# A change to a kernel

A Trainium2 kernel in raw Bass. Each change is traced through the code before it is run; then its result is given, and at the end why.

## The inputs

From the reference program:

~~~python
kernel_name = 'mk_metaformer_d1_conv_nchw256_r4_142b62'
_drawn_inputs = setup_inputs
def setup_inputs(seed: int=0):
    np.random.seed(seed)
    _w = jnp.asarray
    def _rec_inputs():
        import jax
        import jax.numpy as jnp
        _gk = jax.random.key(seed)
        x = -0.0003929 + 0.9999 * jax.random.normal(jax.random.fold_in(_gk, 1), (16, 64, 32, 32), jnp.float32)
        return x
    x = _rec_inputs()
    def _L0_conv_setup():
        import jax, jax.numpy as jnp
        import numpy as np
        from jax import lax
        DN = ('NCHW', 'OHWI', 'NCHW')
        key = jax.random.key(seed)
        k1, k2 = jax.random.split(key)
        N, C_IN, H, W, C_OUT, K = (16, 64, 32, 32, 64, 3)
        x = jax.random.normal(k1, (N, C_IN, H, W), dtype=jnp.float32)
        stdv = 1.0 / np.sqrt(C_IN * K * K)
        weight = jax.random.uniform(k2, (C_OUT, K, K, C_IN), dtype=jnp.float32, minval=-stdv, maxval=stdv)
        return {'x': x, 'weight': weight}
    _L0_conv_all = _L0_conv_setup()
    _L0_conv_in = {k: v for k, v in _L0_conv_all.items() if k in ('weight',)}
    del _L0_conv_all
    def _L0_ffn_setup():
        import math
        import jax, jax.numpy as jnp
        import numpy as np
        CAPACITY_FACTOR = 1.25
        TOP_K = 2
        LN_EPS = 1e-05
        def _layer_norm(x, gamma, beta):
            mu = jnp.mean(x, axis=-1, keepdims=True)
            var = jnp.var(x, axis=-1, keepdims=True)
            return (x - mu) * jax.lax.rsqrt(var + LN_EPS) * gamma + beta
        key = jax.random.key(seed)
        ks = jax.random.split(key, 4)
        B, S, D, F, E = (8, 1024, 64, 128, 8)
        x = jax.random.normal(ks[0], (B, S, D), dtype=jnp.float32)
        Wr = jax.random.normal(ks[1], (D, E), dtype=jnp.float32) / np.sqrt(D)
        br = jnp.zeros((E,), jnp.float32)
        W1 = jax.random.normal(ks[2], (E, D, F), dtype=jnp.float32) / np.sqrt(D)
        b1 = jnp.zeros((E, F), jnp.float32)
        W2 = jax.random.normal(ks[3], (E, F, D), dtype=jnp.float32) / np.sqrt(F)
        b2 = jnp.zeros((E, D), jnp.float32)
        gamma = jnp.ones((D,), jnp.float32)
        beta = jnp.zeros((D,), jnp.float32)
        return {'x': x, 'Wr': Wr, 'br': br, 'W1': W1, 'b1': b1, 'W2': W2, 'b2': b2, 'gamma': gamma, 'beta': beta}
    _L0_ffn_all = _L0_ffn_setup()
    _L0_ffn_in = {k: v for k, v in _L0_ffn_all.items() if k in ('Wr', 'br', 'W1', 'b1', 'W2', 'b2', 'gamma', 'beta')}
    del _L0_ffn_all
    return {'x': x, 'L0_conv_weight': _L0_conv_in['weight'], 'L0_ffn_Wr': _L0_ffn_in['Wr'], 'L0_ffn_br': _L0_ffn_in['br'], 'L0_ffn_W1': _L0_ffn_in['W1'], 'L0_ffn_b1': _L0_ffn_in['b1'], 'L0_ffn_W2': _L0_ffn_in['W2'], 'L0_ffn_b2': _L0_ffn_in['b2'], 'L0_ffn_gamma': _L0_ffn_in['gamma'], 'L0_ffn_beta': _L0_ffn_in['beta']}
def setup_inputs(seed=0):
    import zlib
    import numpy as np
    out = dict(_drawn_inputs(seed))
    spreads = {'L0_ffn_br': (0.0, 0.1),
     'L0_ffn_b1': (0.0, 0.8),
     'L0_ffn_b2': (0.0, 0.8),
     'L0_ffn_gamma': (1.0, 0.6),
     'L0_ffn_beta': (0.0, 0.8)}
    factors = {'L0_ffn_Wr': 8.0}
    for name, (base, spread) in spreads.items():
        noise = np.random.default_rng([zlib.crc32(name.encode()), seed]).standard_normal(out[name].shape)
        drawn = base * np.exp(spread * noise) if base else spread * noise
        out[name] = jnp.asarray(drawn.astype(out[name].dtype))
    for name, factor in factors.items():
        out[name] = (out[name] * factor).astype(out[name].dtype)
    return out
~~~

## The kernel

This version passes the check below. Parts that the changes do not touch are left out, as marked.

~~~python
from contextlib import ExitStack
import numpy as np
import concourse.bass as bass
from concourse import mybir
N_IMG, CH, H, W = 16, 64, 32, 32
TOK = H * W
PAIRS = N_IMG // 2
EXPERTS, FFN = 8, 128
HALF = TOK // 2
ROWS_HALF = H // 2
PW = W + 2
PADDED = (H + 2) * PW
REGIONS = 2 * PADDED
QUARTER = TOK // 4
EPS_LN = 1e-5
CAPACITY = float(-(-N_IMG * TOK * 5 // (4 * EXPERTS)))
RSTD_SCALE = 128.0
C_CENTER, C_SUM, C_IOTA8, C_PART, C_EYE, C_ONES = 0, 128, 160, 168, 169, 185
C_LOAD = C_ONES + 128
C_EPS = C_LOAD + 16
C_ID32 = C_EPS + 1
C32 = C_ID32 + 128
C_NEGMEAN, C_SPREAD, C_ID16 = 0, 128, 640
C16 = C_ID16 + 64
GROUP = [(0, 1), (2, 3), (4, 5), (6, 7)]
GROUPS = len(GROUP)
GROUP += [(PAIRS + p,) for p in range(PAIRS)]
GROUP_OF = {n: g for g, members in enumerate(GROUP) for n in members}
ROOTED = tuple(range(GROUPS)) + (GROUPS + PAIRS - 1,)
SQ_SLOTS = 3
SQ_HALVES = (PAIRS - 1, 2 * PAIRS - 1)
SPREAD_BANK = (5, 5, 5, 0, 5, 2, 5, 2)
ASIDE = 3
DVE_EDGES = 3
FILL_START, FILL_CONV, FILL_SPREAD, FILL_ROUTE, FILL_LAST = 7, 4, (17, 3), (8, 3, 6, 1), (6, 12)
MAGIC = float(0x5F3759DF)
ZERO_OF = [0, 1, 1, 1, 2, 2, 2, 2]
def tokens_ready(p):
    return p + 1 - (p > ASIDE)
def squares_done(n, h):
    return n + 1 + sum(m < n for m in SQ_HALVES) + (n in SQ_HALVES and h == 1)
def constants():
# ... lines 43 to 56 left out
    for j in range(4):
        for b in (0, 1):
            for part in (0, 2):
                d[32 * j + part + b, C_SPREAD + 128 * j + 64 * b:C_SPREAD + 128 * j + 64 * b + 64] = 1 / RSTD_SCALE
    d[0:64, C_ID16:C_ID16 + 64] = np.eye(64)
    return c, d
def metaformer(nc, x, conv_w, Wr, br, W1, b1, W2, b2, gamma, beta, const32, const16, out):
    F32, F16, I32, F8 = mybir.dt.float32, mybir.dt.float16, mybir.dt.int32, mybir.dt.float8e4
    ALU, ACT, AX = mybir.AluOpType, mybir.ActivationFunctionType, mybir.AxisListType
    LO, HI = slice(0, 64), slice(64, 128)
    IMG = (LO, HI)
    x_pairs = x.rearrange("(q b) c h w -> q (b c) (h w)", b=2)
    out_pairs = out.rearrange("(q b) c h w -> q (b c) (h w)", b=2)
    with ExitStack() as ctx:
        def sb(name, shape, dt=F32):
            return ctx.enter_context(nc.sbuf_tensor(name, shape, dt))
        def sem(name):
            return ctx.enter_context(nc.semaphore(name))
# ... lines 75 to 88 left out
        rstd_s = sb("rstd_s", [128, 16, 32], F16)
        rstd_t = sb("rstd_t", [128, 2, HALF], F16)
        c32 = sb("c32", [128, C32])
        c16 = sb("c16", [128, C16], F16)
        cw = sb("cw", [64, 3, 3, 64])
        cws = sb("cws", [64, 3, 3, 64], F16)
# ... lines 95 to 130 left out
        ps = ctx.enter_context(nc.psum_tensor("ps", [128, 8, 512], F32))
# ... lines 132 to 136 left out
        picks_ps = (ps[:, 5, 0:32], ps[:, 6, 0:32])
        b1_ps = ps[:, 4, 0:32]
        b2_ps = ps[:, 7, 112:112 + PAIRS]
        hid_ps = (ps[:, 0:2, :], ps[:, 2:4, :])
        y_ps = ps[:, 5:7, :]
        sum_ps = {(PAIRS - 2, 0): ps[:, 5, :], (PAIRS - 2, 1): ps[:, 6, :], (PAIRS - 1, 0): ps[:, 7, :]}
        def out_spread_ps(p, h):
            return ps[:, 4 + 3 * (1 - h), :] if p < PAIRS - 2 else ps[:, 2 * (PAIRS - 1 - p) + h, :]
        s_x0 = [sem(f"x_half_loaded{h}") for h in range(2)]
        s_x = [sem(f"x_loaded{p}") for p in range(PAIRS)]
        s_c32 = sem("const32_loaded")
        s_c16c = sem("const16_loaded")
        s_id32 = sem("identity_loaded")
        s_cw = sem("conv_weights_loaded")
        s_w1 = sem("w1_loaded")
        s_w2 = sem("w2_loaded")
        s_w = sem("weights_loaded")
        s_zero = sem("zeroed")
        s_zero_v = sem("rstd_columns_zeroed")
        s_cw_sign = sem("conv_weight_signs")
        s_cw_prep = sem("conv_weight_steps")
        s_cw_ord = sem("conv_weights_ordered")
        s_cw_tr = sem("conv_weights_turned")
        s_cw_done = sem("conv_weights_ready")
        s_w1s_act = sem("w1_selected_by_act")
        s_w1s = [sem(f"w1_selected{p}") for p in range(PAIRS)]
        s_w2c = sem("w2_steps")
        s_cen = sem("centred")
        s_sign0 = sem("first_signs_done")
        s_sign = sem("signs_done")
        s_keep = sem("centred_kept")
        s_edge = sem("edge_products")
        s_prod0 = sem("first_products_done")
        s_prod = sem("products_done")
        s_stack = [sem(f"stacked{b}") for b in range(3)]
        s_conv = sem("conv_done")
        s_c16 = sem("conv16_done")
        s_cc = sem("conv_centred")
        s_xc = sem("residual_centred")
        s_sq = sem("squares_done")
        s_var = sem("variances_done")
        s_vt = sem("variances_turned")
        s_newton = sem("rstd_steps")
        s_root = sem("deviation_roots")
        s_high = sem("rstd_high_part")
        s_rt = sem("rstd_rows")
        s_sp = sem("rstd_spread")
        s_u = sem("tokens_done")
        s_ublk = sem("token_sums")
        s_route_pe = sem("route_products")
        s_route = {n: sem(n) for n in (
            "logits", "shift1", "weights1", "relief", "scaled", "shift2", "shift3", "top", "inverse",
            "diagonals", "offsets", "picks", "hot", "dense", "biases")}
        s_route_act = sem("route_scalar_steps")
        s_res = [sem(f"residual_done{p}") for p in range(PAIRS)]
        s_w2s = sem("w2_selected")
        s_up = sem("up_projected")
        s_gelu = sem("hidden_done")
        s_down = sem("down_projected")
        s_z = sem("mixture_centred")
        s_zr = sem("normalised")
        s_sp2 = sem("rstd_spread2")
        s_o = sem("output_done")
        s_dev = sem("deviation_kept")
        s_u_pool = sem("tokens_done_by_pool")
        s_usum = sem("tokens_summed")
        s_sum = sem("output_summed")
        s_beta = sem("beta_added")
        s_o_act = sem("output_copied")
        s_out = sem("output_stored")
        block = ctx.enter_context(nc.Block())
        def padded(ap):
            return ap.rearrange("q (r c) -> q r c", c=PW)
        def rows_of(p, region, h=None, shift=0):
            r0, r1 = (0, H) if h is None else (h * ROWS_HALF, (h + 1) * ROWS_HALF)
            grid = padded(signs[:, p, region * PADDED:(region + 1) * PADDED])
            return grid[:, 1 + r0:1 + r1, 1 + shift:1 + shift + W], edge[:, p % 2, r0:r1, :]
        def edge_product(engine, p, h=None):
            left, products = rows_of(p, 0, h, -1)
            right, _ = rows_of(p, 0, h, 1)
            return engine.tensor_tensor(out=products, in0=left, in1=right, op=ALU.mult)
        def sign_product(engine, p, h=None):
            middle, edges = rows_of(p, 0, h)
            products, _ = rows_of(p, 1, h)
            return engine.tensor_tensor(out=products, in0=edges, in1=middle, op=ALU.mult, saturate=False)
        @block.sync
        def _(sp):
            for h in range(2):
                at = slice(h * HALF, (h + 1) * HALF)
                sp.dma_start(xs[:, 0, at], x_pairs[0][:, at]).then_inc(s_x0[h], 16)
            for p in range(1, 4):
                sp.dma_start(xs[:, p, :], x_pairs[p]).then_inc(s_x[p], 16)
            def load_x(p):
                sp.dma_start(xs[:, p, :], x_pairs[p]).then_inc(s_x[p], 16)
            def load_weights(p):
# ... lines 232 to 248 left out
            def stack_signs(p, b):
                shifted = signs[IMG[b], p, 1:PADDED].rearrange("q (o n) -> q o n", o=1)\
                    .broadcast_to([64, 2, PADDED - 1])
                dst = stack[IMG[1 - b], p % 3, b, :].rearrange("q (o n) -> q o n", o=2)[:, :, 0:PADDED - 1]
                sp.dma_start(dst, shifted).then_inc(s_stack[p % 3], 16)
            def stack_own(p, b, regions):
                at = slice(PADDED * regions[0], PADDED * (regions[-1] + 1))
                sp.dma_start(stack[IMG[b], p % 3, b, at], signs[IMG[b], p, at]).then_inc(s_stack[p % 3], 16)
            def stack_pair(p):
# ... lines 258 to 277 left out
            def select_w1(p):
                for k in range(2):
                    for b in range(2):
                        col = k * 16 + b * PAIRS + p
                        e = sp.value_load(offs[0:1, 1, col:col + 1], min_val=0, max_val=(EXPERTS - 1) * CH)
                        sp.dma_start(w1sel[IMG[b], k, p, :],
                                     W1.rearrange("e d f -> (e d) f")[bass.ds(e, CH), :]).then_inc(s_w1s[p], 16)
# ... lines 285 to 290 left out
            def store_half(p, h):
                at = slice(h * HALF, (h + 1) * HALF)
                sp.dma_start(out_pairs[p][:, at], xs[:, p, at]).then_inc(s_out, 16)
            sp.wait_ge(s_o_act, 1)
# ... lines 295 to 303 left out
        def _(pe):
            def centre(p, h):
# ... lines 306 to 317 left out
                nc.tensor.matmul(cen_ps[p][h], c32[:, C_CENTER:C_CENTER + 128],
                                 xs[:, p, h * HALF:(h + 1) * HALF], start=True, stop=True).then_inc(s_cen, 1)
            def turn_conv_weights():
                pe.wait_ge(s_cw_ord, 6)
                pe.wait_ge(s_c16c, 16)
                tr = early_ps[:, 0:384].bitcast(F16).rearrange("q (n o) -> q n o", o=64)
                n = 0
                for b in range(2):
                    for r in range(3):
                        for h in range(2):
                            mm = nc.tensor.transpose(tr[:, n, :], cwo[:, b, r, h, :, :].rearrange("o t i -> o (t i)"),
                                                     c16[0:64, C_ID16:C_ID16 + 64])
                            n += 1
                mm.then_inc(s_cw_tr, 1)
            def convolve(p, halves=(0, 1)):
                if 0 in halves:
# ... lines 334 to 336 left out
                for h in halves:
# ... lines 338 to 341 left out
                    for r in range(3):
                        for t in range(2):
                            for b in range(2):
                                rows = padded(stack[:, p % 3, b, t * PADDED:(t + 1) * PADDED])
                                at = ROWS_HALF * h + r
                                mm = nc.tensor.matmul(conv_ps[p][IMG[b], h, :], cwT[:, b, r, t, :],
                                                      rows[:, at:at + ROWS_HALF, t:t + W],
                                                      start=(r == 0 and t == 0), stop=(r == 2 and t == 1),
                                                      skip_group_check=True)
                    mm.then_inc(s_conv, 1)
            def centre_conv(p, h):
                pe.wait_ge(s_c16, 2 * p + h + 1)
                nc.tensor.matmul(conv_ps[p][:, h, :], c16[:, C_NEGMEAN:C_NEGMEAN + 128],
                                 conv16[:, p, h * HALF:(h + 1) * HALF], start=False, stop=True,
                                 skip_group_check=True).then_inc(s_cc, 1)
            def variances(g):
                pairs = len(GROUP[g])
                if g == 0:
                    pe.wait_ge(s_keep, 4)
                else:
                    pe.wait_ge(s_vt, g)
                if GROUPS < g < GROUPS + PAIRS - 1:
                    pe.wait_ge(s_zr, 2 * (g - GROUPS))
                run = pairs * QUARTER
                for j in range(4):
                    n, at = GROUP[g][j * run // TOK], j * run % TOK
                    pe.wait_ge(s_sq, squares_done(n, at // HALF))
                    runs = sq[:, n % SQ_SLOTS, at:at + run]
                    mm = nc.tensor.matmul(var_ps[32 * j:32 * j + 32, 0:run], c32[:, C_SUM:C_SUM + 32],
                                          runs, start=True, stop=True)
                mm.then_inc(s_var, 1)
            def spread(p):
                g = GROUP_OF[p]
                if p == GROUP[g][0]:
                    pe.wait_ge(s_rt, g + 1)
                if p == 0:
                    pe.wait_ge(s_keep, 2)
                elif p == 3:
                    pe.wait_ge(s_keep, PAIRS)
                elif p == 5:
                    pe.wait_ge(s_xc, 2 * (PAIRS - 1))
                else:
                    before = max(q for q in range(p) if SPREAD_BANK[q] == SPREAD_BANK[p])
                    pe.wait_ge(s_u, tokens_ready(before))
                for h in range(2):
                    if len(GROUP[g]) == 1:
                        for j in range(2):
                            q = 2 * h + j
                            mm = nc.tensor.matmul(spread_ps[p][:, h, j * QUARTER:(j + 1) * QUARTER],
                                                  c16[:, C_SPREAD + 128 * q:C_SPREAD + 128 * (q + 1)],
                                                  rstd_t[:, g % 2, 0:QUARTER], start=True, stop=True)
                    else:
                        q = 2 * (p - GROUP[g][0]) + h
                        mm = nc.tensor.matmul(spread_ps[p][:, h, :],
                                              c16[:, C_SPREAD + 128 * q:C_SPREAD + 128 * (q + 1)],
                                              rstd_t[:, g % 2, :], start=True, stop=True)
                mm.then_inc(s_sp, 1)
            def fill(n, bank=4):
                for i in range(n):
                    nc.tensor.matmul(ps[:, bank, :], zeros[:, 0:128], zeros[:], start=True, stop=True)
            pe.wait_ge(s_zero_v, 1)
            fill(FILL_START)
            for p in range(4):
                for h in range(2):
                    centre(p, h)
                if p == 0:
                    turn_conv_weights()
            fill(FILL_CONV, 2)
            for p in range(4):
                convolve(p)
                centre(p + 4, 0)
                centre_conv(p, 0)
                centre_conv(p, 1)
                centre(p + 4, 1)
                if p == 2:
                    variances(0)
                elif p == 3:
                    spread(0)
            convolve(4, (0,))
            spread(1)
            convolve(4, (1,))
            centre_conv(4, 0)
            variances(1)
            centre_conv(4, 1)
            convolve(5)
            centre_conv(5, 0)
            centre_conv(5, 1)
            convolve(6, (0,))
            variances(2)
            spread(2)
            spread(3)
            convolve(6, (1,))
            centre_conv(6, 0)
            convolve(7, (0,))
            centre_conv(6, 1)
            convolve(7, (1,))
            centre_conv(7, 0)
            centre_conv(7, 1)
            spread(4)
            spread(5)
            variances(3)
            fill(FILL_SPREAD[0], 0)
            spread(6)
# ... lines 445 to 449 left out
            nc.tensor.matmul(early_ps[0:N_IMG, 0:8], ublk[:].rearrange("q b n -> q (b n)"), wr[:],
                             start=True, stop=True).then_inc(s_route_pe, 1)
            fill(FILL_ROUTE[1], 0)
            pe.wait_ge(s_route["weights1"], 1)
            nc.tensor.matmul(early_ps[0:N_IMG, 8:16], c32[0:N_IMG, C_LOAD:C_LOAD + N_IMG], weight[:, 0, :],
                             start=True, stop=True).then_inc(s_route_pe, 1)
            fill(FILL_ROUTE[2], 0)
            def picks_everywhere(i):
                pe.wait_ge(s_route["diagonals"], 2 - i)
                nc.tensor.matmul(picks_ps[i], c32[0:N_IMG, C_ONES:C_ONES + 128],
                                 diag[:, i, :, :].rearrange("q k n -> q (k n)"), start=True,
                                 stop=True).then_inc(s_route_pe, 1)
            picks_everywhere(1)
            fill(FILL_ROUTE[3], 0)
            def chosen_b1():
                pe.wait_ge(s_route["hot"], 1)
                nc.tensor.matmul(b1_ps, b1f[:], hot[:], start=True, stop=True).then_inc(s_route_pe, 1)
            def chosen_b2():
                pe.wait_ge(s_w2c, 2 * (EXPERTS + 1))
                pe.wait_ge(s_route["dense"], 2)
                for b in range(2):
                    mm = nc.tensor.matmul(b2_ps[IMG[b], :], b2f[:], wden[:, 0, b * PAIRS:(b + 1) * PAIRS],
                                          start=True, stop=True)
                mm.then_inc(s_route_pe, 1)
            def up(p, k):
                n = 2 * p + k
                if p == 0:
                    pe.wait_ge(s_w1s_act, 2 * k + 2)
                elif k == 0:
                    pe.wait_ge(s_w1s[p], 64)
                for h in range(2):
                    if n >= 1:
                        pe.wait_ge(s_gelu, 4 * (n - 1) + 2 * h + 2)
                    for b in range(2):
                        mm = nc.tensor.matmul(hid_ps[b][:, h, :], w1sel[IMG[b], k, p, :],
                                              us[IMG[b], p, h * HALF:(h + 1) * HALF], start=True, stop=True)
                    mm.then_inc(s_up, 1)
            def down(p, k, halves=(0, 1)):
                if 0 in halves:
                    pe.wait_ge(s_w2s, 4 * p + 2 * k + 2)
                    if k == 0 and p >= 1:
                        pe.wait_ge(s_z, p)
                for h in halves:
                    pe.wait_ge(s_gelu, 4 * (2 * p + k) + 2 * h + 2)
                    for b in range(2):
                        mm = nc.tensor.matmul(y_ps[IMG[b], h, :], w2sel[:, k, b, p, :],
                                              hid[:, k, b, h * HALF:(h + 1) * HALF],
                                              start=(k == 0), stop=(k == 1), skip_group_check=True)
                    mm.then_inc(s_down, 1)
            def spread_out(p, h):
                if h == 0:
                    pe.wait_ge(s_rt, GROUPS + p + 1)
                if p == 0 and h == 0:
                    pe.wait_ge(s_route["biases"], 2)
                if h == 0 and 1 <= p < PAIRS - 2:
                    pe.wait_ge(s_zr, 2 * p - 1)
                to = out_spread_ps(p, h)
                for j in range(2):
                    q = 2 * h + j
                    mm = nc.tensor.matmul(to[:, j * QUARTER:(j + 1) * QUARTER],
                                          c16[:, C_SPREAD + 128 * q:C_SPREAD + 128 * (q + 1)],
                                          rstd_t[:, (GROUPS + p) % 2, 0:QUARTER],
                                          start=True, stop=True)
                mm.then_inc(s_sp2, 1)
            def add_input(p, h):
                if (p, h) == (PAIRS - 2, 0):
                    pe.wait_ge(s_id32, 16)
                    pe.wait_ge(s_z, PAIRS + 1)
                pe.wait_ge(s_beta, p - (PAIRS - 2) + 1)
                nc.tensor.matmul(sum_ps[p, h], c32[:, C_ID32:C_ID32 + 128], xs[:, p, h * HALF:(h + 1) * HALF],
                                 start=True, stop=False, skip_group_check=True)
            def add_normalised(p, h):
                pe.wait_ge(s_zr, 2 * p + h + 1)
                nc.tensor.matmul(sum_ps[p, h], c32[:, C_ID32:C_ID32 + 128], us[:, p, h * HALF:(h + 1) * HALF],
                                 start=False, stop=True, skip_group_check=True).then_inc(s_sum, 1)
            chosen_b1()
            last = PAIRS - 1
            for p in range(PAIRS):
                up(p, 0)
                if p == 0:
                    picks_everywhere(0)
                    chosen_b2()
                else:
                    down(p - 1, 1)
                up(p, 1)
                if p >= 2:
                    spread_out(p - 2, 0)
                    spread_out(p - 2, 1)
                if p < last:
                    down(p, 0)
                if 1 <= p < last:
                    variances(GROUPS + p - 1)
            down(last, 0, (0,))
            variances(GROUPS + last - 1)
            down(last, 0, (1,))
            down(last, 1)
            fill(FILL_LAST[0], 0)
            variances(GROUPS + last)
            for h in range(2):
                spread_out(last - 1, h)
            add_input(last - 1, 0)
            add_input(last - 1, 1)
            add_input(last, 0)
            for h in range(2):
                spread_out(last, h)
            add_normalised(last - 1, 0)
            add_normalised(last - 1, 1)
            add_normalised(last, 0)
        @block.scalar
        def _(act):
            act.dma_start(c32[:, 0:C_ID32], const32[:, 0:C_ID32]).then_inc(s_c32, 16)
            act.dma_start(cw[:], conv_w).then_inc(s_cw, 16)
            act.dma_start(c16[:], const16).then_inc(s_c16c, 16)
            nc.scalar.preload_act_table(ACT.Sqrt)
            act.wait_ge(s_cw, 16)
            nc.scalar.activation(cws[:], cw[:], ACT.Sign).then_inc(s_cw_sign, 1)
            def centred_parts(p):
                if p != 3:
                    at = (0, 1) if p != 1 else (5, 6)
                    return [(slice(0, H), slice(0, TOK), ps[:, at[0]:at[1] + 1, :].rearrange("q h n -> q (h n)"))]
                return [(slice(h * ROWS_HALF, (h + 1) * ROWS_HALF), slice(h * HALF, (h + 1) * HALF), cen_ps[p][h])
                        for h in range(2)]
            def signs_of(p):
                act.wait_ge(s_zero, 1 + ZERO_OF[p])
                grid = padded(signs[:, p, 0:PADDED])[:, 1:1 + H, 1:1 + W]
                if p == 0:
                    for h in range(2):
                        act.wait_ge(s_cen, h + 1)
                        nc.scalar.activation(grid[:, h * ROWS_HALF:(h + 1) * ROWS_HALF, :],
                                             cen_ps[p][h].rearrange("q (r c) -> q r c", c=W), ACT.Sign,
                                             saturate=False).then_inc(s_sign0, 1)
                else:
                    act.wait_ge(s_cen, 2 * p + 2)
                    for rows, cols, centred in centred_parts(p):
                        sign = nc.scalar.activation(grid[:, rows, :], centred.rearrange("q (r c) -> q r c", c=W),
                                                    ACT.Sign, saturate=False)
                    sign.then_inc(s_sign, 1)
                for rows, cols, centred in centred_parts(p):
                    keep = nc.scalar.activation(us[:, p, cols], centred, ACT.Copy)
                keep.then_inc(s_keep, 1)
            def keep_conv(p, halves=(0, 1)):
                for h in halves:
                    act.wait_ge(s_conv, 2 * p + h + 1)
                    nc.scalar.activation(conv16[:, p, h * HALF:(h + 1) * HALF], conv_ps[p][:, h, :],
                                         ACT.Copy).then_inc(s_c16, 1)
            def square(n, h=None):
                if n < PAIRS:
                    act.wait_ge(s_xc, 2 * n + 2 - (h == 0))
                else:
                    act.wait_ge(s_z, n - PAIRS + (h or 0) + 1)
                if n >= SQ_SLOTS and not h:
                    act.wait_ge(s_var, GROUP_OF[n - SQ_SLOTS] + 1)
                at = slice(0, TOK) if h is None else slice(h * HALF, (h + 1) * HALF)
                nc.scalar.activation(sq[:, n % SQ_SLOTS, at], us[:, n % PAIRS, at], ACT.Square).then_inc(s_sq, 1)
            def keep_deviation():
                act.wait_ge(s_sp, ASIDE + 1)
                act.wait_ge(s_prod, PAIRS - 1)
                nc.scalar.activation(dev, spread_ps[ASIDE].rearrange("q h n -> q (h n)"), ACT.Copy)\
                    .then_inc(s_dev, 1)
            def root(g):
                run = len(GROUP[g]) * QUARTER
                act.wait_ge(s_vt, g + 1)
                nc.scalar.activation(deviation[:, 0:run // 32, :],
                                     var_t[:, 0:run].rearrange("q (a c) -> q a c", c=32)[:, :, 0:2], ACT.Sqrt,
                                     bias=c32[:, C_EPS:C_EPS + 1], scale=RSTD_SCALE ** -2).then_inc(s_root, 1)
            for p in range(4):
                signs_of(p)
            keep_conv(0)
            signs_of(4)
            square(0)
            keep_conv(1)
            signs_of(5)
            keep_conv(2, (0,))
            square(1)
            keep_conv(2, (1,))
            signs_of(6)
            root(0)
            square(2)
            keep_conv(3)
            signs_of(7)
            square(3)
            keep_conv(4)
            square(4)
            root(1)
            keep_conv(5)
            square(5)
            keep_conv(6, (0,))
            root(2)
            keep_deviation()
            keep_conv(6, (1,))
            keep_conv(7)
            square(6)
            for h in range(2):
                square(7, h)
            act.wait_ge(s_u_pool, 1)
            nc.scalar.activation(dev, us[:, ASIDE, :], ACT.Copy, accum_out=usum[:, ASIDE:ASIDE + 1]).then_inc(s_usum, 1)
            def centre_expert_weights():
                act.wait_ge(s_w2, 32)
                for e in range(EXPERTS):
                    nc.scalar.activation(w2j[:, e, :], w2f[:, e, :], ACT.Copy, scale=-1.0 / CH,
                                         accum_out=w2m[:, e:e + 1]).then_inc(s_w2c, 1)
                nc.scalar.activation(b2j[:], b2f[:], ACT.Copy, scale=-1.0 / CH, accum_out=b2m[:]).then_inc(s_w2c, 1)
                act.wait_ge(s_w2c, EXPERTS + 1)
                for e in range(EXPERTS):
                    nc.scalar.activation(w2f[:, e, :], w2f[:, e, :], ACT.Identity,
                                         bias=w2m[:, e:e + 1]).then_inc(s_w2c, 1)
                nc.scalar.activation(b2f[:], b2f[:], ACT.Identity, bias=b2m[:]).then_inc(s_w2c, 1)
# ... lines 657 to 659 left out
            for n, (source, result, shift) in enumerate(((logit[:, 0, :], expo[:, 0, :], neg_top[:, 0:1]),
                                                         (logit[:, 1, :], expo[:, 1, :], neg_top[:, 1:2]),
                                                         (top_shifted[:], top_exp[:], 0.0))):
                act.wait_ge(s_route[f"shift{n + 1}"], 1)
                nc.scalar.activation(result, source, ACT.Exp, bias=shift,
                                     accum_out=total[:, n:n + 1]).then_inc(s_route_act, 1)
            nc.scalar.activation(warm[:], c32[:, C_ONES:C_ONES + 1], ACT.Gelu)
            act.wait_ge(s_w1, 32)
            act.wait_ge(s_route["offsets"], 1)
            for k in range(2):
                for b in range(2):
                    col = k * 16 + b * PAIRS
                    e = act.value_load(offs[0:1, 0, col:col + 1], min_val=0, max_val=(EXPERTS - 1) * FFN)
                    nc.scalar.activation(w1sel[IMG[b], k, 0, :],
                                         w1f[:].rearrange("q e f -> q (e f)")[IMG[b], bass.ds(e, FFN)],
                                         ACT.Copy).then_inc(s_w1s_act, 1)
            def gelu(p, k, h):
                for b in range(2):
                    act.wait_ge(s_up, 2 * (2 * p + k) + h + 1)
                    if p == 0 and k == 0 and h == 0:
                        act.wait_ge(s_route["biases"], 1)
                    if p >= 1:
                        act.wait_ge(s_down, 4 * (p - 1) + 2 * k + h + 1)
                    col = k * 16 + b * PAIRS + p
                    nc.scalar.activation(hid[:, k, b, h * HALF:(h + 1) * HALF], hid_ps[b][:, h, :], ACT.Gelu,
                                         bias=b1sel[:, col:col + 1]).then_inc(s_gelu, 1)
            for p in range(PAIRS):
# ... lines 687 to 692 left out
                if p >= PAIRS - 2:
                    act.wait_ge(s_res[p], 16)
                    nc.scalar.activation(xs[:, p, :], xs[:, p, :], ACT.Identity, bias=bet[:]).then_inc(s_beta, 1)
            nc.scalar.preload_act_table(ACT.Sqrt)
            for h in range(2):
                square(2 * PAIRS - 1, h)
            root(GROUPS + PAIRS - 1)
            for n, (p, h) in enumerate(((PAIRS - 2, 0), (PAIRS - 2, 1), (PAIRS - 1, 0))):
                act.wait_ge(s_sum, n + 1)
                nc.scalar.activation(xs[:, p, h * HALF:(h + 1) * HALF], sum_ps[p, h], ACT.Copy).then_inc(s_o_act, 1)
        @block.gpsimd
        def _(pool):
# ... lines 705 to 709 left out
            def product(p):
                if p > DVE_EDGES:
                    pool.wait_ge(s_sign, p)
                    pool.wait_ge(s_prod, p - 2)
                    edge_product(nc.gpsimd, p).then_inc(s_edge, 1)
                pool.wait_ge(s_edge, p + 2)
                sign_product(nc.gpsimd, p).then_inc(s_prod, 1)
            def keep_residual(p):
                pool.wait_ge(s_c16, 2 * p + 2)
                pool.dma_start(xs[:, p, :], conv16[:, p, :], accum_op=ALU.add).then_inc(s_res[p], 16)
# ... lines 720 to 722 left out
            pool.wait_ge(s_dev, 1)
            nc.gpsimd.tensor_tensor(out=us[:, ASIDE, :], in0=us[:, ASIDE, :], in1=dev,
                                    op=ALU.mult).then_inc(s_u_pool, 1)
            table = w2f[:].rearrange("q e d -> q (e d)")
            def select_w2(p):
                for k in range(2):
                    for b in range(2):
                        col = k * 16 + b * PAIRS + p
                        e = pool.value_load(offs[0:1, 1, col:col + 1], min_val=0, max_val=(EXPERTS - 1) * CH)
                        nc.gpsimd.tensor_tensor(out=w2sel[:, k, b, p, :], in0=table[:, bass.ds(e, CH)],
                                                in1=picks[:, k, b * PAIRS + p:b * PAIRS + p + 1].broadcast_to([128, CH]),
                                                op=ALU.mult).then_inc(s_w2s, 1)
# ... lines 735 to 741 left out
        def _(dve):
# ... lines 743 to 745 left out
            def edges(p):
                dve.wait_ge(s_sign, p)
                if p == 2:
                    dve.wait_ge(s_prod0, 2)
                elif p > 2:
                    dve.wait_ge(s_prod, p - 2)
                edge_product(nc.vector, p).then_inc(s_edge, 1)
# ... lines 753 to 759 left out
                                               op0=ALU.mult, op1=ALU.mult).then_inc(s_cw_ord, 1)
                nc.vector.tensor_scalar(cwo[:, 0, :, 0, :, :], cws[:, :, 0:2, :], 0.5, None, ALU.mult).then_inc(s_cw_ord, 1)
                for t in range(2):
                    i = nc.vector.tensor_scalar(cwo[:, 1, :, 0, t, :], cws[:, :, 1 - t, :], 0.5, None, ALU.mult)
                    if t == 1:
                        i.then_inc(s_cw_ord, 1)
                nc.vector.tensor_scalar(cwo[:, 0, :, 1, 1, :], cws[:, :, 2, :], 0.5, None, ALU.mult).then_inc(s_cw_ord, 1)
                nc.vector.tensor_scalar(cwo[:, 1, :, 1, 0, :], cws[:, :, 2, :], 0.5, None, ALU.mult).then_inc(s_cw_ord, 1)
            steps = [0]
            def step(i):
                steps[0] += 1
                i.then_inc(s_newton, 1)
                dve.wait_ge(s_newton, steps[0])
            def views(g):
                return (stat[:, i, 0:8 * len(GROUP[g]), :] for i in range(4))
            def estimate(g):
                V, run = nc.vector, len(GROUP[g]) * QUARTER
                v, y, a, b = views(g)
                dve.wait_ge(s_var, g + 1)
                V.transpose(var_t[:, 0:run], var_ps[:, 0:run]).then_inc(s_vt, 1)
                dve.wait_ge(s_vt, g + 1)
                step(V.tensor_scalar(v, var_t[:, 0:run].rearrange("q (a c) -> q a c", c=32)[:, :, 0:2],
                                     RSTD_SCALE ** -2, EPS_LN * RSTD_SCALE ** -2, ALU.mult, ALU.add))
                if g in ROOTED:
                    return
                step(V.tensor_scalar(y.bitcast(I32), v.bitcast(I32), -0.5, MAGIC, ALU.mult, ALU.add))
                step(V.tensor_tensor(out=a, in0=y, in1=y, op=ALU.mult))
                step(V.tensor_tensor(out=a, in0=a, in1=v, op=ALU.mult))
                step(V.tensor_scalar(b, a, 0.375, -1.25, ALU.mult, ALU.add))
                step(V.tensor_tensor(out=b, in0=b, in1=a, op=ALU.mult))
                step(V.scalar_tensor_tensor(out=y, in0=b, scalar=1.875, in1=y, op0=ALU.add, op1=ALU.mult))
            def refine(g):
                V, n = nc.vector, 8 * len(GROUP[g])
                v, y, a, b = views(g)
                if g in ROOTED:
                    dve.wait_ge(s_root, ROOTED.index(g) + 1)
                    step(V.reciprocal(y, deviation[:, 0:n, :]))
                step(V.tensor_tensor(out=a, in0=y, in1=y, op=ALU.mult))
                step(V.scalar_tensor_tensor(out=a, in0=a, scalar=-0.5, in1=v, op0=ALU.mult, op1=ALU.mult))
                if g == 0:
                    dve.wait_ge(s_zero_v, 2)
                V.scalar_tensor_tensor(out=rstd_s[:, 0:n, 0:2], in0=a, scalar=1.5, in1=y, op0=ALU.add,
                                       op1=ALU.mult).then_inc(s_high, 1)
                step(V.scalar_tensor_tensor(out=b, in0=a, scalar=1.5, in1=y, op0=ALU.add, op1=ALU.mult))
                dve.wait_ge(s_high, g + 1)
                step(V.tensor_tensor(out=rstd_s[:, 0:n, 2:4], in0=b, in1=rstd_s[:, 0:n, 0:2], op=ALU.subtract))
                if 2 <= g <= GROUPS + 1:
                    dve.wait_ge(s_sp, GROUP[g - 2][-1] + 1)
                elif g > GROUPS + 1:
                    dve.wait_ge(s_sp2, 2 * (g - 1 - GROUPS))
                V.transpose(rstd_t[:, g % 2, 0:32 * n],
                            rstd_s[:, 0:n, :].rearrange("q a c -> q (a c)")).then_inc(s_rt, 1)
            def inverse_deviations(g):
                estimate(g)
                refine(g)
            def residual(p):
                for h in range(2):
                    half = us[:, p, h * HALF:(h + 1) * HALF]
                    dve.wait_ge(s_cc, 2 * p + h + 1)
                    nc.vector.tensor_tensor(out=half, in0=half, in1=conv_ps[p][:, h, :], op=ALU.add).then_inc(s_xc, 1)
            def tokens(p):
                dve.wait_ge(s_sp, p + 1)
                nc.vector.scalar_tensor_tensor(out=us[:, p, :], in0=us[:, p, :], scalar=1.0,
                                               in1=spread_ps[p].rearrange("q h n -> q (h n)"), op0=ALU.mult, op1=ALU.mult,
                                               accum_out=usum[:, p:p + 1]).then_inc(s_u, 1)
            order_conv_weights()
            for h in range(2):
                dve.wait_ge(s_sign0, h + 1)
                edge_product(nc.vector, 0, h).then_inc(s_edge, 1)
                dve.wait_ge(s_edge, h + 1)
                sign_product(nc.vector, 0, h).then_inc(s_prod0, 1)
            dve.wait_ge(s_cw_tr, 1)
            nc.vector.tensor_copy(cwT[:].rearrange("q b r t o -> q (b r t o)"),
                                  early_ps[:, 0:384].bitcast(F16)).then_inc(s_cw_done, 1)
            for p in range(1, DVE_EDGES + 1):
                edges(p)
            for p in range(4):
                residual(p)
                if p == 2:
                    inverse_deviations(0)
            tokens(0)
            tokens(1)
            residual(4)
            estimate(1)
            residual(5)
            refine(1)
            estimate(2)
            tokens(2)
            residual(6)
            refine(2)
            residual(7)
            tokens(4)
            inverse_deviations(3)
            for p in range(5, PAIRS):
                tokens(p)
            dve.wait_ge(s_u, PAIRS - 1)
            dve.wait_ge(s_usum, 1)
            dve.wait_ge(s_ublk, 1)
            nc.vector.tensor_copy(ublk[LO, 0, :], usum[LO, :]).then_inc(s_ublk, 1)
            nc.vector.tensor_copy(ublk[HI, 1, :], usum[HI, :]).then_inc(s_ublk, 1)
            V = nc.vector
            def then(name, i, value=1):
                i.then_inc(s_route[name], 1)
                dve.wait_ge(s_route[name], value)
            dve.wait_ge(s_route_pe, 1)
            then("logits", V.scalar_tensor_tensor(out=logit[:, 0, :], in0=early_ps[0:16, 0:8], scalar=1.0 / TOK,
                                                  in1=brs[:], op0=ALU.mult, op1=ALU.add))
            V.tensor_reduce(neg_top[:, 0:1], logit[:, 0, :], AX.X, ALU.max, negate=True).then_inc(s_route["shift1"], 1)
            dve.wait_ge(s_route_act, 1)
            then("inverse", V.reciprocal(inverse[:, 0:1], total[:, 0:1]), 1)
# ... lines 870 to 873 left out
            then("scaled", V.scalar_tensor_tensor(out=logit[:, 1, :], in0=relief[:], scalar=1.0, in1=weight[:, 0, :],
                                                  op0=ALU.min, op1=ALU.mult))
            V.tensor_reduce(neg_top[:, 1:2], logit[:, 1, :], AX.X, ALU.max, negate=True).then_inc(s_route["shift2"], 1)
            dve.wait_ge(s_route_act, 2)
            V.max(top8[:], expo[:, 1, :]).then_inc(s_route["top"], 1)
# ... lines 879 to 902 left out
            V.tensor_copy(b1sel[:], b1_ps).then_inc(s_route["biases"], 1)
# ... lines 904 to 910 left out
            then("biases", V.tensor_copy(b2sel[:], b2_ps), 2)
            last = PAIRS - 1
            def mixture(p, h=None):
                at = slice(0, TOK) if h is None else slice(h * HALF, (h + 1) * HALF)
                dve.wait_ge(s_down, 4 * p + 4 - (h == 0))
                nc.vector.scalar_tensor_tensor(out=us[:, p, at], in0=y_ps.rearrange("q h n -> q (h n)")[:, at],
                                               scalar=b2sel[:, p:p + 1], in1=us[:, p, at],
                                               op0=ALU.add, op1=ALU.add).then_inc(s_z, 1)
            def normalise(p, h):
                dve.wait_ge(s_sp2, 2 * p + h + 1)
                half = us[:, p, h * HALF:(h + 1) * HALF]
                spread = out_spread_ps(p, h)
                nc.vector.scalar_tensor_tensor(out=half, in0=half, scalar=gam[:], in1=spread,
                                               op0=ALU.mult, op1=ALU.mult).then_inc(s_zr, 1)
            def output(p, h=None):
                at = slice(0, TOK) if h is None else slice(h * HALF, (h + 1) * HALF)
                dve.wait_ge(s_zr, 2 * p + 2)
                dve.wait_ge(s_res[p], 16)
                if p < last:
                    nc.vector.scalar_tensor_tensor(out=xs[:, p, at], in0=us[:, p, at], scalar=bet[:],
                                                   in1=xs[:, p, at], op0=ALU.add, op1=ALU.add).then_inc(s_o, 1)
                else:
                    dve.wait_ge(s_beta, 2)
                    nc.vector.tensor_tensor(out=xs[:, p, at], in0=us[:, p, at], in1=xs[:, p, at],
                                            op=ALU.add).then_inc(s_o, 1)
            for p in range(PAIRS):
# ... lines 937 to 942 left out
                if 1 <= p < last:
                    inverse_deviations(GROUPS + p - 1)
            estimate(GROUPS + last - 1)
            for h in range(2):
                mixture(last, h)
            refine(GROUPS + last - 1)
            estimate(GROUPS + last)
            refine(GROUPS + last)
            for h in range(2):
                normalise(last - 1, h)
# ... lines 953 to 955 left out
_INS = ["x", "L0_conv_weight", "L0_ffn_Wr", "L0_ffn_br", "L0_ffn_W1", "L0_ffn_b1", "L0_ffn_W2", "L0_ffn_b2",
        "L0_ffn_gamma", "L0_ffn_beta"]
def kernel(**inputs):
# ... lines 959 to 962 left out
    arrays, args = {}, []
    c32, c16 = constants()
    for name, a in [(n, np.ascontiguousarray(inputs[n])) for n in _INS] + [("const32", c32), ("const16", c16)]:
        arrays[f"in_{name}"] = a
        args.append(nc.dram_tensor(f"in_{name}", a.shape, _mybir.dt.from_np(a.dtype), kind="ExternalInput").ap())
    args.append(nc.dram_tensor("out_0", (N_IMG, CH, H, W), _mybir.dt.float32, kind="ExternalOutput").ap())
# ... lines 969 to 971 left out
~~~

## The check

Each version is built for the chip and then run in the instruction-level simulator with its race detector on. The run must end, and the outputs must be finite and agree with the reference within bounds. A version can fail by a data race, a semaphore race, a deadlock, NaN or inf, wrong values, a read of memory that it has not written, or a refusal by the build. The simulator fills memory that was never written with NaN and refuses most reads of bytes that still belong to an earlier tile. The race detector takes semaphore waits and drains, with what follows from them, as order. Queue order serves between TensorE's matmuls and transposes, except in the row-tile case below; on another engine it does not order a compute instruction's write after an earlier compute instruction's read, whatever the distance. It also counts as data races, when nothing orders them, two engines on one PSUM bank and 32-partition quadrant, reads included; two matmuls from different row tiles of one tiling mode into one bank and quadrant; and two Pool instructions in which different Q7 cores both read or both write the same 16 partitions, the cores being counted from each operand's start partition. A wait on an engine's compute instruction covers its earlier compute instructions. Most reads of SBUF or PSUM bytes last written under another tensor's name are refused, padding included.

## Change 1, to the kernel above

~~~diff
--- before.py
+++ after.py
@@ -387,14 +387,16 @@
                     if len(GROUP[g]) == 1:
                         for j in range(2):
                             q = 2 * h + j
+                            rows = slice(32 * q, 32 * q + 32)
                             mm = nc.tensor.matmul(spread_ps[p][:, h, j * QUARTER:(j + 1) * QUARTER],
-                                                  c16[:, C_SPREAD + 128 * q:C_SPREAD + 128 * (q + 1)],
-                                                  rstd_t[:, g % 2, 0:QUARTER], start=True, stop=True)
+                                                  c16[rows, C_SPREAD + 128 * q:C_SPREAD + 128 * (q + 1)],
+                                                  rstd_t[rows, g % 2, 0:QUARTER], start=True, stop=True)
                     else:
                         q = 2 * (p - GROUP[g][0]) + h
+                        rows = slice(32 * q, 32 * q + 32)
                         mm = nc.tensor.matmul(spread_ps[p][:, h, :],
-                                              c16[:, C_SPREAD + 128 * q:C_SPREAD + 128 * (q + 1)],
-                                              rstd_t[:, g % 2, :], start=True, stop=True)
+                                              c16[rows, C_SPREAD + 128 * q:C_SPREAD + 128 * (q + 1)],
+                                              rstd_t[rows, g % 2, :], start=True, stop=True)
                 mm.then_inc(s_sp, 1)
             def fill(n, bank=4):
                 for i in range(n):
@@ -506,9 +508,10 @@
                 to = out_spread_ps(p, h)
                 for j in range(2):
                     q = 2 * h + j
+                    rows = slice(32 * q, 32 * q + 32)
                     mm = nc.tensor.matmul(to[:, j * QUARTER:(j + 1) * QUARTER],
-                                          c16[:, C_SPREAD + 128 * q:C_SPREAD + 128 * (q + 1)],
-                                          rstd_t[:, (GROUPS + p) % 2, 0:QUARTER],
+                                          c16[rows, C_SPREAD + 128 * q:C_SPREAD + 128 * (q + 1)],
+                                          rstd_t[rows, (GROUPS + p) % 2, 0:QUARTER],
                                           start=True, stop=True)
                 mm.then_inc(s_sp2, 1)
             def add_input(p, h):
~~~

### Trace

1. The diff, hunk by hunk.
 - Hunk 1a, `spread`, branch `len(GROUP[g]) == 1`: both operands shrink from 128 partitions to `rows = slice(32 * q, 32 * q + 32)`. The output slice of `spread_ps[p]`, the flags and `s_sp` are unchanged.
 - Hunk 1b, `spread`, branch for two-pair groups: the same restriction with `q = 2 * (p - GROUP[g][0]) + h`, output one whole half `spread_ps[p][:, h, :]`.
 - Hunk 2, `spread_out`: the same restriction with `q = 2 * h + j`, output `to[:, j * QUARTER:(j + 1) * QUARTER]`, then `s_sp2`.
 - No semaphore, wait, bank or buffer changes. The contraction K goes from 128 to 32, and the operands' start partition becomes 0, 32, 64 or 96.

2. Are the sums still right? `constants` is left out in part, but the printed loop writes `d[32 * j + part + b, C_SPREAD + 128 * j + 64 * b:...]` for `part` in (0, 2) and b in (0, 1). Column block j is filled by that loop only in rows 32j to 32j+3. For q = 3 these are rows 96 to 99, inside `slice(96, 128)`. For q = 0 they are rows 0 to 3, inside `slice(0, 32)`. The dropped rows contribute nothing by the printed fill, so arithmetic gives no reason for wrong values.

3. Are the operands written before they are read? `c16` is loaded whole by `act.dma_start(c16[:], const16)`. `rstd_t[:, g % 2, 0:32 * n]` is written on all 128 partitions by `V.transpose(...)` with `s_rt`. With n = 8 that is 256 columns, which is QUARTER; with n = 16 it is 512. The strips are subsets of what was read before, and the `s_rt` waits in `spread` and `spread_out` remain. Nothing unwritten is read.

4. Is a K=32 matmul starting at partition 96 legal? Both operands of each matmul share the same `rows`, so their row positions agree. The Trainium skill's TensorE page allows tile positions at 0/32/64/96, the row coming from where the two SBUF operands start. The outputs start at partition 0 with 128 columns of the stationary operand, so the column tile is 0. By the printed facts the operands are legal.

5. Which branches run? `GROUP` starts with (0,1), (2,3), (4,5), (6,7), then singles numbered 8 to 15. `spread(p)` runs for p = 0..7, with `GROUP_OF[p]` in 0..3, each of length 2. So hunk 1a never executes, and hunk 1b serves every `spread`. `spread_out` serves the eight singles.

6. Hunk 1b: do two row tiles meet in one bank? `spread(0)`: g = 0, h = 0 gives q = 0, rows 0:32; h = 1 gives q = 1, rows 32:64. `spread_ps` is defined on a left-out line, but the halves are indexed by h and each is 512 fp32 columns, a full 2 KiB, so each h is its own bank. Within one `spread` the two row tiles go to different banks.
 - Between calls: `spread(1)` uses q = 2, 3, and `SPREAD_BANK` gives it 5 as it gave p = 0. It first executes `pe.wait_ge(s_u, tokens_ready(before))`, with before = 0 and value 1. `tokens(0)` increments `s_u` only after `dve.wait_ge(s_sp, p + 1)`, so the earlier writes have completed.
 - Middle trip, p = 4: before = 2, so `s_u >= 3`. In the DVE order `tokens` 0, 1, 2, 4, the third is `tokens(2)`; the bank is drained.
 - Last, p = 7: SPREAD_BANK 2, before = 5, `tokens_ready(5)` = 5. The DVE order 0, 1, 2, 4, 5 makes `tokens(5)` the fifth. Closed.
 - p = 3 and p = 5 are first users of their entries and wait on `s_keep` and `s_xc`; no earlier 32-row strip shares those banks.

7. Hunk 2: the same question for `spread_out(0, 0)`. `out_spread_ps(0, 0)` is `ps[:, 4 + 3 * (1 - h), :]` = `ps[:, 7, :]`, a single bank.
 - j = 0: q = 0, operands on partitions 0:32, row tile 0, output bank 7 columns 0:256, all 128 partitions.
 - j = 1: q = 1, operands on partitions 32:64, row tile 32, output bank 7 columns 256:512, all 128 partitions.
 These are two matmuls in the same 32-row mode, from different row tiles, into bank 7 in all four quadrants. The columns are disjoint, but the unit that matters is bank and quadrant.

8. Does anything order those two? Between them stand only the Python loop lines; `mm.then_inc(s_sp2, 1)` is attached once, after the loop. No wait, drain or other instruction separates j = 0 from j = 1. Queue order on TensorE does not serve across row tiles of one tiling mode in one bank and quadrant. The Trainium skill's PSUM page says that different row tiles cannot access the same bank at the same time and that software must synchronise them; it reports a collision error for four or more fp32 columns per matmul, and each one here writes 256. The passing version used all 128 rows for both, hence one row tile, where queue order was enough. The suspicion is confirmed.

9. Is it the exception or the rule? `spread_out(0, 1)`: bank 4, q = 2 and 3, row tiles 64 and 96, the same conflict. Middle, p = 3: banks 7 and 4 again, same pairs. Last, p = 7: `ps[:, 2 * (PAIRS - 1 - p) + h, :]` gives banks 0 and 1, with the pairs (0, 32) and (64, 96). All sixteen calls contain it.

10. Other row-tiled neighbours: `up` uses `w1sel[IMG[b], ...]`, 64 partitions each, with `hid_ps[b]` in banks 0:2 and 2:4, so its two row tiles keep separate banks. This also has a different mode from the 32-row strips. While p < 6, `spread_out` keeps to banks 4 and 7, apart from `up`. No further fault arises here.

11. Could another failure come first? Waits and increments are untouched, so deadlock and semaphore races have no new source. The operands are legal by step 4, and the values agree by step 2. `spread` runs earlier but is clean by step 6. The first fault expected is the unordered pair in `spread_out(0, 0)` on bank 7, present on every schedule. The forecast is a data race of the PSUM bank kind.

Verdict before the run: it fails with a data race (chance of passing: 5 in 100).

### Result

The version failed with a data race.

~~~text
PsumBankConflict: PSUM bank conflict (core 0): PE WRITE(ps) and the earlier PE WRITE(ps) both use PSUM bank 7, partitions 0-31, and nothing orders them: the earlier instruction is PE instruction #369 and engine PE is only synchronized with PE instructions through #360. PSUM collision: two Tensor Engine matmuls from different row tiles (stationary operands at SBUF partitions 0 and 32, tiling mode 32x128) write the same PSUM bank quadrant (partitions 0-127 and 0-127) without ordering. The PE array runs different row tiles of one tiling mode concurrently; on trn2 this is NRT error 1004 (PSUM_COLLISION) at 4 or more fp32 columns per matmul and silently wrong sums at 1-2 columns.
Prior Instruction I-1038 :  PE Matmult wait:S[biases]>=2 out=[dt.float32@ps_set+3584:[[4096, 128], [1, 256]]] in=[dt.float16@rstd_t_set:[[1024, 32], [1, 256]], dt.float16@c16_set+128:[[704, 32], [1, 128]]] start_tensor_calc=True stop_tensor_calc=True tile_size=(32, 128) tile_position=(0, 0) 
Current Instruction I-1039 :  PE Matmult out=[dt.float32@ps_set+3840:[[4096, 128], [1, 256]]] in=[dt.float16@rstd_t_set+32768:[[1024, 32], [1, 256]], dt.float16@c16_set+22784:[[704, 32], [1, 128]]] start_tensor_calc=True stop_tensor_calc=True tile_size=(32, 128) tile_position=(32, 0)  update:S[rstd_spread2]++1
~~~

## Trying a fix

Step 8 found it: PE I-1038 (tile_position (0, 0)) and I-1039 (tile_position (32, 0)) write bank 7 unordered in `spread_out(0, 0)`. Both quarters of a bank need one row tile; a 64-row strip per `h` supplies it. The unused single-pair branch of `spread` has the same slip.

~~~diff
--- before.py
+++ after.py
@@ -388,5 +388,5 @@
                         for j in range(2):
                             q = 2 * h + j
-                            rows = slice(32 * q, 32 * q + 32)
+                            rows = slice(64 * h, 64 * h + 64)
                             mm = nc.tensor.matmul(spread_ps[p][:, h, j * QUARTER:(j + 1) * QUARTER],
                                                   c16[rows, C_SPREAD + 128 * q:C_SPREAD + 128 * (q + 1)],
@@ -509,5 +509,5 @@
                 for j in range(2):
                     q = 2 * h + j
-                    rows = slice(32 * q, 32 * q + 32)
+                    rows = slice(64 * h, 64 * h + 64)
                     mm = nc.tensor.matmul(to[:, j * QUARTER:(j + 1) * QUARTER],
                                           c16[rows, C_SPREAD + 128 * q:C_SPREAD + 128 * (q + 1)],
~~~

Strip `64 * h` holds rows `32 * q` onward for both q = 2h and 2h + 1, so sums stay and each bank has one row tile, where queue order serves. New risk: `up` also uses 64-row tiles. For p below 6 its banks 0 to 3 differ from 4 and 7; for p = 6 and 7 the `s_gelu` waits in `down` already cover every `up`. No semaphore count changes, so a pass is likely. Chance of passing: 93 in 100.

The patched version passed the check.

The patched version passed, so the check accepts both quarters of a bank from one 64-row tile; it was not run on a chip. The patch cures the fault. One row tile for both quarters is not the only cure: a semaphore wait that orders the second matmul after the first would serve too. The patch gives up part of the narrowing in `spread_out`, 64 rows in place of 32, where the kernel before the change had 128, and keeps the two-pair strips. The single-pair edit never executes, so no run tested it. That the sums stay rests on `constants`, partly left out.

## Why change 1 failed

The rule that decides the case, in the message and the Trainium skill's PSUM page, is that different row tiles of one tiling mode may run at once and must not write one bank and quadrant unordered. Before the change both matmuls contracted over all 128 partitions, so they were one row tile and queue order served. A chip would be harmed: the message gives error 1004 at four or more columns.

The trace in hindsight. The forecast of the trace was right. Step 7 decided it and step 8 closed it. The result settles that strips at partitions 0 and 32 pass the build, as step 4 held, and that `spread`, which runs earlier, did not trip first. The patched version passes with the two-pair strips kept, which supports steps 2 and 6. Step 6 rests on the left-out definition of `spread_ps` and, for p = 7, on a call that is not printed; step 2 rests on a partly left-out `constants`. The fifteen further `spread_out` calls of step 9 were not run in their 32-row form past the first conflict; the patched version ran them with 64-row strips.

To carry over. When a change narrows a matmul's contraction to strips of 32 or 64 partitions, list the row tile and PSUM bank of each neighbouring matmul: two different row tiles of one tiling mode writing one bank and quadrant need an explicit order, even with disjoint columns.
